# A change to a kernel

A Trainium2 kernel in Tile. Each change is traced through the code before it is run; then its result is given, and at the end why.

## The inputs

From the reference program:

~~~python
kernel_name = 'mk_adj_resnorm_d4_adj_64_5ce835'
~~~

The reference program's inputs, by name, type and shape:

~~~text
x: float32 [3327, 64]
adj: float32 [3327, 3327]
L0_gnn_t: float32 [1]
L1_gnn_att_W: float32 [128, 1]
L1_gnn_att_b: float32 [1]
L2_gnn_W: float32 [2, 128, 64]
L3_gnn_weight: float32 [64, 64]
L3_gnn_bias: float32 [64]
~~~

## The kernel

This version passes the check below. Parts that the changes do not touch are left out, as marked.

~~~python
from contextlib import ExitStack
import numpy as np
import concourse.bass as bass
import concourse.tile as tile
from concourse import mybir
from concourse.masks import make_identity
from concourse._compat import with_exitstack
F32 = mybir.dt.float32
BF16 = mybir.dt.bfloat16
I16 = mybir.dt.int16
I32 = mybir.dt.int32
AF = mybir.ActivationFunctionType
ALU = mybir.AluOpType
AX = mybir.AxisListType
PSUM = bass.MemoryType.PSUM
P = 128
N = 3327
NB = 26
NP = NB * P
D = 64
CW = 416
HALF = NP // 2
NBH = NB // 2
def slot(jb):
    return 2 * (jb % NBH) + jb // NBH
CPH = HALF // CW
QW = NP // 4
CPQ = QW // CW
EARLY = 4
LATE = 2
UNDER_WAY = 4
LN_EPS = 1e-5
MIN_NORM = 1e-15
ATANH_MAX = float(np.float32(1.0 - 1e-7))
MAX_NORM = 1.0 - 0.004
# ... lines 36 to 47 left out
AHEAD = 3
STEP = float(2**7)
# ... lines 50 to 63 left out
):
    nc = tc.nc
    const = ctx.enter_context(tc.tile_pool(name="const", bufs=1))
    small = ctx.enter_context(tc.tile_pool(name="small", bufs=2))
    xpool = ctx.enter_context(tc.tile_pool(name="xpool", bufs=2))
    early = ctx.enter_context(tc.tile_pool(name="early", bufs=1))
# ... lines 70 to 75 left out
    ident = const.tile([P, P], F32, name="ident")
    make_identity(nc, ident)
    lj = const.tile([P, NB, D], F32, name="lj")
# ... lines 79 to 87 left out
    ones = const.tile([P, 1], F32, name="ones")
# ... lines 89 to 99 left out
    warm = const.tile([P, 1], F32, name="warm_r")
    nc.scalar.activation(warm, ones, AF.Sqrt)
    kept = {}
    for jb in range(NB - 1, NB - EARLY - 1, -1):
        kept[jb] = early.tile([P, NP], F32, name=f"kept_{jb}")
# ... lines 105 to 108 left out
    w2_dg = const.tile([P, 4, P], F32, name="w2_dg")
    both_m = const.tile([P, 2 * P], F32, name="both_m")
    w3_dg = both_m[:, P:]
# ... lines 112 to 116 left out
    with nc.allow_non_contiguous_dma(reason="two short columns"):
        for h in range(2):
            rows = slice(h * D, (h + 1) * D)
# ... lines 120 to 131 left out
    tri_f = const.tile([P, P], F32, name="tri_f")
# ... lines 133 to 141 left out
    center = both_m[:, :P]
    nc.vector.memset(center, 0.0)
    for h in range(2):
        rows = slice(h * D, (h + 1) * D)
# ... lines 146 to 150 left out
    all_m = const.tile([P, P + 2], F32, name="all_m")
    nc.vector.tensor_copy(all_m[:, :P], ident)
    nc.vector.tensor_copy(all_m[:, P:], ident[:, D - 1 :: D])
    for h in range(2):
        rows, last = slice(h * D, (h + 1) * D), slice((h + 1) * D - 1, (h + 1) * D)
        nc.vector.tensor_scalar(all_m[rows, last], ident[rows, last], -1.0, None, ALU.add)
    but_last = const.tile([P, 2], F32, name="but_last")
# ... lines 158 to 160 left out
    tri = const.tile([P, P], BF16, name="tri")
    rest = const.tile([P, P], BF16, name="rest")
    def block(pool, jb, **kw):
        at = pool.tile([P, NP], F32, **kw)
        nc.sync.dma_start(at, adjT[jb * P : (jb + 1) * P, :])
        return at
    fours = [(g, min(4, NBH - g)) for g in range(0, NBH, 4)]
    threes = [(g, min(3, NBH - g)) for g in range(0, NBH, 3)]
    def bc(v, width=D):
        return v.unsqueeze(2).to_broadcast([P, NB, width])
    def stat(tag):
        return small.tile([P, NB], F32, tag=tag, name=tag)
    def dot(nat, a, b, tag):
        prod = nat.tile([P, NB, D], F32, tag="prod", name=f"prod_{tag}")
# ... lines 175 to 179 left out
        nc.vector.tensor_reduce(r, prod, axis=AX.X, op=ALU.add)
        return r
    def rsqrt(v, tag, w=NB):
        r0 = stat(f"{tag}_r0")[:, :w]
# ... lines 184 to 192 left out
    def layernorm(nat, h, xn):
        mean = stat("ln_mean")
        nc.vector.tensor_reduce(mean, h, axis=AX.X, op=ALU.add)
        nc.vector.tensor_scalar(mean, mean, 1.0 / D, None, ALU.mult)
        nc.vector.tensor_tensor(h, h, bc(mean), ALU.subtract)
        var = dot(nat, h, h, "ln_var")
        nc.vector.tensor_scalar(var, var, 1.0 / D, LN_EPS, ALU.mult, ALU.add)
        nc.vector.tensor_tensor(xn, h, bc(rsqrt(var, "ln")), ALU.mult)
    def to_columns(ps, src, width, dst, name):
        for g in range(0, NB, 4):
            n = min(4, NB - g)
            pt = ps.tile([P, 4 * P], F32, tag="pt", name=f"pt_{name}_{g}")
            for c in range(n):
                nc.tensor.transpose(pt[:width, c * P : (c + 1) * P], src[:, slot(g + c), :], ident)
            copy = nc.vector.tensor_copy if (g // 4) % 2 else nc.scalar.copy
            copy(dst[:width, g * P : (g + n) * P], pt[:width, : n * P])
    def by_half(v):
        return v.rearrange("p (n h) d -> p n h d", h=2)
    def stack_columns(ps, src, dst, name):
        pairs = by_half(src)
        for g in range(0, NBH, 4):
            n = min(4, NBH - g)
            pt = ps.tile([P, 4 * P], F32, tag="pt", name=f"pt_{name}_{g}")
            for c in range(n):
                nc.tensor.transpose(
                    pt[:, c * P : (c + 1) * P],
                    pairs[:, g + c].rearrange("p h d -> p (h d)"),
                    ident,
                )
            copy = nc.vector.tensor_copy if (g // 4) % 2 else nc.scalar.copy
            copy(dst[:, g * P : (g + n) * P], pt[:, : n * P])
    def to_rows(ps, src, width, name):
        per = 512 // width
        for g, n in ((0, 7), (7, 6), (13, 7), (20, 6)):
            pt = ps.tile([P, per, width], F32, tag="pr", name=f"pr_{name}_{g}")
            for c in range(n):
                nc.tensor.transpose(
                    pt[:, c, :], src[:width, (g + c) * P : (g + c + 1) * P], ident[:width, :width]
                )
            yield g, n, pt[:, :n, :]
    def layer_3_constants():
        nc.gpsimd.tensor_copy(tri, tri_f)
        nc.gpsimd.tensor_scalar(rest, tri_f, -1.0, -STEP, ALU.mult, ALU.add)
        nc.gpsimd.tensor_scalar(w3_dg, w3_dg, float(2**27), None, ALU.mult)
    def centred_weights(ps):
        pw = ps.tile([P, P], F32, name="pw_3")
# ... lines 239 to 245 stand in the diff
        l3m = None
        in_order = ctx.enter_context(ExitStack())
        in_order.enter_context(tc.manual_schedule(engines={mybir.EngineType.PE}))
        steps = [(h, jb) for h in range(2) for jb in range(NB - 1, -1, -1)]
        mask, ws = {}, {}
        def masks(q):
            nonlocal l3m
            if l3m is None:
                more_ctx.close()
                l3m = ctx.enter_context(
                    tc.tile_pool(name="l3m", bufs=AHEAD + 3, reuse_waits="tile")
# ... lines 257 to 260 left out
            half = slice(h * HALF, (h + 1) * HALF)
            if jb in kept:
                at = kept[jb][:, half]
            else:
                at = l3w.tile([P, HALF], F32, tag="ah", bufs=4, name=f"ah_{h}_{jb}")
                nc.sync.dma_start(at, adjT[jb * P : (jb + 1) * P, half])
            mask[q] = l3m.tile([P, HALF], BF16, tag="mask", name=f"mask_{h}_{jb}")
            nc.vector.tensor_scalar(mask[q], at, 0.0, None, ALU.not_equal)
        groups = fours
        def to_stack(ps, src, dst, g, n, copy, name):
            pt = ps.tile([P, 4 * P], F32, tag="pt", name=f"pt_{name}_{g}")
            for c in range(n):
                nc.tensor.transpose(
                    pt[:, c * P : (c + 1) * P],
                    by_half(src)[:, g + c].rearrange("p h d -> p (h d)"), ident,
                )
            copy(dst[:, g * P : (g + n) * P], pt[:, : n * P])
        def node_products(ps, hT, w, g, n, name):
            pt = ps.tile([P, 4, 2, D], F32, tag="pn", name=f"pn_{name}_{g}")
# ... lines 280 to 287 left out
        l3c = ctx.enter_context(
            tc.tile_pool(name="l3c", bufs=1, space=PSUM, side="right", reuse_waits="tile")
# ... lines 290 to 297 left out
        with tc.tile_pool(name="l2p", bufs=2, space=PSUM, reuse_waits="tile") as l2p:
            for k in range(2):
                hw = lj
                nxt = cols.tile([P, HALF], F32, tag="hT", name=f"hT_{k + 1}")
                begun = set()
                def turned(i):
                    to_stack(l2p, x2, hT, *groups[i], nc.scalar.copy, "x2")
                groups = fours if k else threes
                def top(i, copy=nc.vector.tensor_copy):
                    g, n = groups[i]
                    pn = node_products(l2p, hT, w2_dg[:, 2 * k, :], g, n, f"l2_{k}")
                    copy(by_half(hw)[:, g : g + n], pn)
                def bottom(c):
                    nc.tensor.matmul(
                        acc[c], w2_dg[:, 2 * k + 1, :], hT[:, c * CW : (c + 1) * CW],
                        start=c not in begun, stop=False, skip_group_check=True,
                    )
                    begun.add(c)
                def add(c, jb, last=False):
                    for h in range(2):
                        o = h * HALF + c * CW
                        nc.tensor.matmul(
                            acc[c][h * D : (h + 1) * D, :], hw[:, slot(jb), :],
                            blocks[jb][:, o : o + CW], start=c not in begun, stop=last,
# ... lines 322 to 324 left out
                stay = list(kept)
                if k:
                    stay.sort(key=lambda jb: jb >= NB - EARLY)
                n_end = 3 if k else 2
                stay, end = stay[:-n_end], stay[-n_end:]
                others = [jb for jb in range(NB) if jb not in kept and jb not in ready]
                share = -(-len(others) // len(stay))
                order = list(ready)
                if k:
                    order, others, share = order + others[:5], others[5:], 3
# ... lines 335 to 341 stand in the diff
                    turned(2)
                    top(1)
                    for c in range(CPH):
                        add(c, order[0])
                    turned(3)
                    top(2)
                    turned(4)
                    top(3)
                    for c in range(CPH):
                        add(c, order[1])
                    top(4)
                    for c in range(CPH):
                        bottom(c)
# ... lines 355 to 361 stand in the diff
                    top(1)
                    bottom(2)
                    for c in range(CPH - 1):
                        add(c, order[0])
                    top(2)
                    bottom(CPH - 1)
                    add(CPH - 1, order[0])
                    top(3)
                    order = order[1:]
                seen, held = {}, {}
                for i, jb in enumerate(order):
                    if jb not in blocks:
                        if len(seen) % (UNDER_WAY + 2) < 2 and (k == 0 or len(seen) < 2):
                            blocks[jb] = held[jb] = block(more, jb, tag="bt", name=f"bt_l2_{k}_{jb}")
                        else:
                            blocks[jb] = block(strm, jb, tag="at", name=f"at_l2_{k}_{jb}")
# ... lines 378 to 383 stand in the diff
                def chunk_end(c):
                    for jb in end:
                        add(c, jb, jb == end[-1])
                    nc.scalar.activation(nxt[:, c * CW : (c + 1) * CW], acc[c], AF.Tanh)
                if k:
                    break
                for c in range(CPH):
                    chunk_end(c)
                last = sorted(list(seen)[-UNDER_WAY - 2 :], key=lambda jb: jb not in held)
                ready = {jb: seen[jb] for jb in last}
                hT = nxt
        def count(c, mat, q, start):
            for e in range(2):
                of = slice((2 * c + e) * CW, (2 * c + e + 1) * CW)
                nc.tensor.matmul(
                    cnt[c][:, e, :], mat, mask[q][:, of], start=start,
                    stop=(mat is tri), skip_group_check=True,
                )
        def read(c, q, vector):
# ... lines 403 to 405 left out
            w = l3w.tile(
                [P, 2, CW], BF16, tag=f"w{c}", bufs=LEAD + GROUP + 2, name=f"w_{h}_{jb}_{c}"
# ... lines 408 to 413 left out
        def advance(c, q):
            if q + 1 >= len(steps):
                return
            first = steps[q + 1][1] == NB - 1
# ... lines 418 to 426 left out
        kept = {jb: at for jb, at in kept.items() if jb >= NB - EARLY}
        l3n = ctx.enter_context(tc.tile_pool(name="l3n", bufs=1, reuse_waits="tile"))
        hid = l3n.tile([P, NB, D], F32, name="hid")
        sq = l3n.tile([P, NB, D], F32, name="sq")
        var = stat("l_var")
# ... lines 432 to 434 left out
        l3w = ctx.enter_context(tc.tile_pool(name="l3w", bufs=2, reuse_waits="tile"))
# ... lines 436 to 438 left out
        both = {}
        def slots(i):
            g, n = parts[i]
            return slice(2 * g, 2 * (g + n))
# ... lines 443 to 449 left out
            pt = l3t.tile([P, 4, 2 * P], F32, tag="both", name=f"both_{i}")
# ... lines 451 to 458 left out
        def squares(i):
            nc.scalar.activation(halves(sq[:, slots(i)]), both[i][0], AF.Square, scale=0.125)
        def sums(i):
            nc.vector.tensor_reduce(var[:, slots(i)], sq[:, slots(i)], axis=AX.X, op=ALU.add)
        def roots(sl):
            v, y, t, p = (t[:, sl] for t in (var, y_all, e_all, p_all))
            tt, stt = nc.vector.tensor_tensor, nc.vector.scalar_tensor_tensor
# ... lines 466 to 492 left out
        def rest_of(i):
            sl = slots(i)
            nc.vector.tensor_tensor(rr[:, sl], rr[:, sl], s12[:, sl, 0, :], ALU.subtract)
        def other_parts(i):
            sl = slots(i)
            nc.scalar.copy(s12[:, sl, 1, :], rr[:, sl])
            nc.gpsimd.tensor_tensor(s3[:, sl], rr[:, sl], s12[:, sl, 1, :], ALU.subtract)
        with tc.tile_pool(name="l3t", bufs=2, space=PSUM, reuse_waits="tile") as l3t:
# ... lines 501 to 549 left out
        l3a = ctx.enter_context(
            tc.tile_pool(name="l3a", bufs=2, space=PSUM, reuse_waits="tile")
# ... lines 552 to 555 left out
        def products(q, c):
            h, jb = steps[q]
            first, last = jb == NB - 1, jb == 0
# ... lines 559 to 602 left out
        def store(queue, h, hh, s):
            o = h * HALF
            last = min(s.stop, (N - o) // P)
# ... lines 606 to 634 left out
        def last_out(h, accT):
# ... lines 636 to 655 left out
            rows = N - h * HALF - (NBH - 1) * P
            for s, queue in zip(parts, (nc.sync, nc.scalar, nc.sync)):
# ... lines 658 to 660 left out
                if store(queue, h, hh, s):
                    nc.scalar.dma_start(out[N - rows :], hh[:rows, NBH - 1])
# ... lines 663 to 683 left out
                    products(p, c)
                if q < len(steps):
                    advance(c, q)
                if turn:
                    next(first_out)
            if first_out is not None and not turn:
                next(first_out, None)
        last_out(1, sums_out(1))
# ... lines 692 to 699 stand in the diff
        )
        vq = l1.tile([P, 3, NB], F32, name="vq")
        rq = l1.tile([P, 2, NB], F32, name="rq")
        r2 = l1.tile([P, 2, NB], F32, name="r2")
        flag = l1.tile([1, 1], I32, name="flag")
        xc = xpool.tile([P, NB, D], F32, tag="x", name="xc")
        vec, sca = nc.vector.tensor_tensor, nc.vector.tensor_scalar
        stt = nc.vector.scalar_tensor_tensor
        with tc.tile_pool(name="l1a", bufs=1) as l1a, tc.tile_pool(
            name="l1ap", bufs=1, space=PSUM
        ) as l1ap:
# ... lines 711 to 713 left out
            xT = l1a.tile([P, HALF], F32, name="xT_0")
            idle = l1ap.tile([P, 4 * P], F32, name="idle")
            for _ in range(3):
                nc.tensor.matmul(idle, ident, center_4, start=True, stop=True)
            pw = l1ap.tile([P, 4], F32, name="pw")
            attw_c = l1a.tile([P, 4], F32, name="attw_c")
            halves = (slice(0, None, 2), slice(1, None, 2))
            for h in halves:
                nc.vector.tensor_reduce(sums[:, h], x0[:, h, :], axis=AX.X, op=ALU.add)
            for h in halves:
                stt(
                    xc[:, h, :], sums[:, h].unsqueeze(2).to_broadcast([P, NBH, D]), -1.0 / D,
                    x0[:, h, :], op0=ALU.mult, op1=ALU.add,
                )
            for h, c in zip(halves, (x0, xc)):
                nc.gpsimd.tensor_tensor(
                    lj[:, h, : D - 1], c[:, h, : D - 1],
                    c[:, h, D - 1 : D].to_broadcast([P, NBH, D - 1]), ALU.subtract,
                )
            pr = l1ap.tile([P, NBH, 2, 2], F32, name="pr")
            turned = []
            for i, g in enumerate(range(0, NBH, 4)):
                n = min(4, NBH - g)
                pt = l1ap.tile([P, 4 * P], F32, tag="pt", bufs=4, name=f"pt_x_{g}")
# ... lines 738 to 757 left out
            nc.vector.tensor_reduce(lows, low, axis=AX.X, op=ALU.add)
            root = l1a.tile([P, 2, NB], F32, name="root")
            n_low = l1ap.tile([1, 1], F32, name="n_low")
            for i, (g, n) in enumerate(turned):
                if i == 3:
                    nc.tensor.matmul(n_low, lows, ones, start=True, stop=True)
# ... lines 764 to 768 left out
                if i in (0, 3):
                    w = 2 if i else 4
                    nc.tensor.matmul(
                        idle[:, : w * P], ident, center_4[:, :w], start=True, stop=True
                    )
            nc.scalar.activation(root, vq[:, :2], AF.Sqrt)
            nc.scalar.activation(warm, ones, AF.Sigmoid)
            nc.vector.reciprocal(root, root)
            t = l1a.tile([P, 2, NB], F32, name="t")
            vec(t, vq[:, :2], root, ALU.mult)
            nc.vector.tensor_copy(flag, n_low)
            vec(t, t, root, ALU.mult)
            stt(r2, t, -3.0, root, op0=ALU.add, op1=ALU.mult)
            prs = pr.rearrange("p n h t -> p (n h) t")
            stt(lf, prs[:, :, 0], -0.5 * LOG_NORM, r2[:, 0], op0=ALU.mult, op1=ALU.mult)
            stt(rb, prs[:, :, 1], -0.5 * LOG_NORM, r2[:, 0], op0=ALU.mult, op1=ALU.mult)
            nc.vector.reciprocal(rq, vq[:, 1:])
            sca(rb, rb, attb_sb, None, ALU.add)
            sca(s, r2[:, 1], -0.45, None, ALU.mult)
            vec(g1, vq[:, 2], rq[:, 0], ALU.mult)
            vec(ga, vq[:, 1], rq[:, 1], ALU.mult)
            stt(inv_s, vq[:, 1], -0.5 / 0.9, r2[:, 1], op0=ALU.mult, op1=ALU.mult)
            sca(aa, g1, -1.0, 1.0, ALU.mult, ALU.add)
# ... lines 792 to 798 stand in the diff
                name="n1c", bufs=1, space=PSUM, reuse_waits="tile"
            ) as n1c, ExitStack() as pairs:
                first_ps = ExitStack()
# ... lines 802 to 808 stand in the diff
                lfT = n1.tile([NB, P], F32, name="lfT")
                lf_rows = dram.tile([NB, P], F32, name="lf_rows")
                xv = n1.tile([P, NB, D], F32, name="xv")
                lbh = lb.rearrange("p (h k) -> p h k", h=2)
                TW = [P, 2, CW]
                order = [
                    b + NBH * h
                    for g in (range(12, 8, -1), range(8, 4, -1), range(4, 0, -1), (0,))
# ... lines 817 to 819 left out
                def load(cp, jb):
                    of = slice(cp * 2 * CW, (cp + 1) * 2 * CW)
                    if jb in kept:
                        return kept[jb].rearrange("p (h k) -> p h k", h=2)[:, :, of]
                    at = n1w.tile([P, 2, 2 * CW], F32, tag="at", bufs=4, name=f"at1_{cp}_{jb}")
                    rows = adjT[jb * P : (jb + 1) * P, :].rearrange("p (h k) -> p h k", h=2)
                    nc.sync.dma_start(at, rows[:, :, of])
# ... lines 827 to 829 left out
                def attention(pair):
                    if pair >= len(tiles) // 2:
                        return
                    cp, jb, _ = tiles[2 * pair]
                    at, sl = load(cp, jb), slot(jb)
                    sg = n1w.tile([P, 2, 2 * CW], F32, tag="sg", name=f"sg_{pair}")
                    lbs = lbh[:, :, cp * 2 * CW : (cp + 1) * 2 * CW]
                    def sigmoid(of):
                        nc.scalar.activation(
                            sg[:, :, of], lbs[:, :, of], AF.Sigmoid, bias=rb[:, sl : sl + 1]
                        )
                    chunks = (slice(0, CW), slice(CW, 2 * CW))
# ... lines 842 to 850 left out
                def products(t):
# ... lines 852 to 856 left out
                    pq = n1q.tile([P, 2, 512], F32, tag="pq", name=f"pq_{t}")[:, :, :CW]
                    for h in range(2):
                        rows = slice(h * D, (h + 1) * D)
# ... lines 860 to 864 left out
                def linear(t):
                    if t >= len(tiles):
                        return
                    one = slice(slot(tiles[t][1]), slot(tiles[t][1]) + 1)
# ... lines 869 to 900 left out
                def left(pt, b, n):
                    for k in range(n):
                        sl = slot(b + k)
# ... lines 904 to 945 left out
                    pt = n1q.tile([P, 2, 512], F32, tag="pq", name=f"prep_{name}")
                    return [made(pt[:, k], *part) for k, part in enumerate(parts)]
                def made(pt, make, b, n):
                    dst, src = make(pt, b, n)
                    def copy(to=nc.scalar.copy):
                        to(dst, src)
                        if make is right and b < 9:
                            change_over(b, n)
                    return copy
                def rows_of_i(first, last):
                    sl = slice(2 * first, 2 * last)
# ... lines 957 to 961 left out
                def rows_of_sums(jb):
                    sl = slot(jb)
# ... lines 964 to 973 left out
                with tc.manual_schedule(
                    engines={
# ... lines 976 to 978 left out
                ):
                    copy = nc.vector.tensor_copy
# ... lines 981 to 1008 left out
                    n1q = pairs.enter_context(
                        tc.tile_pool(name="n1q", bufs=3, space=PSUM, reuse_waits="tile")
# ... lines 1011 to 1020 left out
                    for t in range(len(tiles)):
# ... lines 1022 to 1034 left out
                        if t == len(tiles) - 4:
                            of = slice(0, 2 * CW)
                            nc.gpsimd.tensor_tensor(xm[:, of], mT[:, of], ljT[0][:, of], ALU.mult)
                        if t == len(tiles) - 3:
                            pq = n1q.tile([P, 2, 512], F32, tag="pq", name="pq_early")
                            pm = pq[:, :, : 3 * (P + 2)].rearrange("p a (k w) -> p a k w", k=3)
                            for b in range(6):
                                nc.tensor.matmul(
                                    pm[:, b // 3, b % 3], mT[:, b * P : (b + 1) * P], all_m,
                                    start=True, stop=True,
                                )
                        if t == len(tiles) - 2:
                            nc.scalar.activation(
                                sq_e.rearrange("p (a k h) d -> p a k (h d)", a=2, k=3),
                                pm[..., :P], AF.Square,
                            )
# ... lines 1051 to 1071 stand in the diff
                    r = st(tag)
                    vec(r, a, b, op)
                    return r
                def lin(a, scale, shift, tag, op0=mul, op1=add):
                    r = st(tag)
                    sca(r, a, scale, shift, op0, op1)
                    return r
                def both(a, scalar, b, tag, op0, op1):
                    r = st(tag)
# ... lines 1081 to 1103 stand in the diff
                            pm[:, k], mT[:, (g + k) * P : (g + k + 1) * P], all_m,
# ... lines 1105 to 1138 stand in the diff
                ux = of(sub, gp, ka, "ux")
# ... lines 1140 to 1154 stand in the diff
                uy = of(mul, th, ux, "uy")
                y2 = of(mul, th, th, "y2")
                be = of(mul, th, g2, "be")
                y1 = lin(y2, 1.0, None, "y1", add, ALU.bypass)
                ca = both(uy, 2.0, y1, "ca", mul, add)
# ... lines 1160 to 1222 stand in the diff
            with tc.tile_pool(name="g0", bufs=1) as g0:
                nc.vector.tensor_copy(aa, dot(g0, x1, x1, "a"))
            sca(g1, aa, -1.0, 1.0, ALU.mult, ALU.add)
            xn2 = stat("xn2")
            sca(xn2, aa, MIN_NORM * MIN_NORM, None, ALU.max)
            nc.vector.tensor_copy(rxn, rsqrt(xn2, "xn"))
            vec(xn, xn2, rxn, ALU.mult)
            sca(gs, g1, MIN_NORM, None, ALU.max)
            sca(gs, gs, -256.0, None, ALU.mult)
            n2 = stat("n2")
            sca(n2, aa, MIN_DIST2, None, ALU.max)
            rn = rsqrt(n2, "pn")
            pn = stat("pn")
            vec(pn, n2, rn, ALU.mult)
            sca(pn, pn, ATANH_MAX, None, ALU.min)
            lm = stat("lm")
            nc.scalar.activation(lpn, pn, AF.Ln, bias=1.0, scale=1.0)
            nc.scalar.activation(lm, pn, AF.Ln, bias=1.0, scale=-1.0)
            vec(lpn, lpn, lm, ALU.subtract)
            vec(lpn, lpn, rn, ALU.mult)
            sca(lpn, lpn, 0.5, None, ALU.mult)
            with tc.tile_pool(name="g1", bufs=1) as gp:
                wl_neg = gp.tile([D, P], F32, name="wl_neg")
                nc.vector.memset(wl_neg, -1.0)
                sca(wl_neg, wl_neg, attw_sb[:, 0:1], None, ALU.mult)
                mT = gp.tile([D + 1, NP], F32, name="mTg")
                xv = gp.tile([P, NB, D + 1], F32, name="xvg")
                nrb = gp.tile([P, NB], F32, name="nrb")
                xrT = gp.tile([D + 2, NP], F32, name="xrT")
                xdT = gp.tile([D + 2, NP], F32, name="xdT")
                xeT = gp.tile([D + 2, NP], F32, name="xeT")
                lneg = gp.tile([P, NP], F32, name="lneg")
                a3 = aa.unsqueeze(2)
                with tc.tile_pool(name="g1a", bufs=1) as ga_, tc.tile_pool(
# ... lines 1257 to 1284 left out
                with tc.tile_pool(name="g1w", bufs=1) as gw, tc.tile_pool(
                    name="g1acc", bufs=1, space=PSUM
                ) as gacc, tc.tile_pool(name="g1p", bufs=2, space=PSUM) as gpp:
                    for q in range(NP // CW):
                        of = slice(q * CW, (q + 1) * CW)
                        acc = gacc.tile([D + 1, CW], F32, tag="acc", name=f"accg_{q}")
                        for jb in range(NB):
                            k = f"{q}_{jb}"
                            at = gw.tile([P, CW], F32, tag="at", bufs=2, name=f"atg_{k}")
# ... lines 1294 to 1313 left out
                            pq = gw.tile([P, CW], F32, tag="pq", name=f"pqg_{k}")
# ... lines 1315 to 1322 left out
                            st = gw.tile([P, CW], F32, tag="st", name=f"st_{k}")
# ... lines 1324 to 1338 left out
                with tc.tile_pool(name="g1t", bufs=2, space=PSUM) as gt:
                    for i, (g, n, pt) in enumerate(to_rows(gt, mT, D + 1, "m")):
                        copy = nc.vector.tensor_copy if i % 2 else nc.scalar.copy
                        copy(m[:, slot(g) : slot(g) + 2 * n - 1 : 2, :], pt)
        def any_end(m, x1, x2):
            with tc.tile_pool(name="l1e", bufs=1) as l1e:
                xm = dot(l1e, x1, m[:, :, :D], "xm")
# ... lines 1346 to 1356 left out
                u2 = dot(l1e, u, u, "u2")
# ... lines 1358 to 1361 left out
                th = stat("th")
# ... lines 1363 to 1366 left out
                y2 = dot(l1e, tmp, tmp, "y2")
                uy = dot(l1e, u, tmp, "uy")
                p1, ca, dn = stat("p1"), stat("ca"), stat("dn")
                nc.vector.tensor_scalar(p1, uy, 2.0, 1.0, ALU.mult, ALU.add)
                nc.vector.tensor_tensor(ca, p1, y2, ALU.add)
                nc.vector.tensor_tensor(dn, u2, y2, ALU.mult)
                nc.vector.tensor_tensor(dn, dn, p1, ALU.add)
                nc.vector.tensor_scalar(dn, dn, MIN_NORM, None, ALU.max)
                nc.vector.reciprocal(dn, dn)
# ... lines 1376 to 1378 left out
                nc.vector.tensor_tensor(u, u, bc(dn), ALU.mult)
                on2 = dot(l1e, u, u, "on2")
                nc.vector.tensor_scalar(on2, on2, MIN_NORM * MIN_NORM, None, ALU.max)
                pf = stat("pf")
                nc.vector.tensor_scalar(pf, rsqrt(on2, "on"), MAX_NORM, 1.0, ALU.mult, ALU.min)
                nc.vector.tensor_tensor(u, u, bc(pf), ALU.mult)
                nc.vector.tensor_tensor(u, u, x1, ALU.add)
                layernorm(l1e, u, x2)
        def blocks_ahead(arm):
            ahead_ctx = arm.enter_context(ExitStack())
            late = ahead_ctx.enter_context(
                tc.tile_pool(name="late", bufs=1, side="right", reuse_waits="tile")
            )
            strm = ahead_ctx.enter_context(
                tc.tile_pool(name="strm", bufs=UNDER_WAY, side="right", reuse_waits="tile")
            )
            all_kept, ready = dict(kept), {}
            for jb in range(UNDER_WAY):
                ready[jb] = block(strm, jb, tag="at", name=f"at_l2_0_{jb}")
            for jb in range(NB - EARLY - LATE, NB - EARLY):
                all_kept[jb] = block(late, jb, name=f"kept_{jb}")
            return all_kept, ready, ahead_ctx, strm
        x2 = xpool.tile([P, NB, D], F32, tag="x", name="x2")
        n_below = nc.values_load(flag[0:1, 0:1])
        with tc.If(n_below == 0) as norms:
# ... lines 1404 to 1416 stand in the diff
                with tc.tile_pool(name="g1m", bufs=1) as g1m:
                    m = g1m.tile([P, NB, D + 1], F32, name="m")
                    any_norm(m, x1)
                    layer_3_constants()
                    with tc.tile_pool(name="g3", bufs=1, space=PSUM) as g3:
# ... lines 1422 to 1428 stand in the diff
    xp = np.zeros((NP, D), np.float32)
    xp[:N] = np.asarray(x)
    adjT = np.zeros((NP, NP), np.float32)
    adjT[:N, :N] = np.asarray(adj).T
    arrays = {
        "in_x": xp,
        "in_adjT": adjT,
        "in_att_w": np.ascontiguousarray(L1_gnn_att_W),
# ... lines 1437 to 1442 left out
    args = [
        nc.dram_tensor(name, a.shape, mybir.dt.from_np(a.dtype), kind="ExternalInput").ap()
        for name, a in arrays.items()
# ... lines 1446 to 1451 left out
~~~

## The check

Each version is built for the chip and then run in the instruction-level simulator with its race detector on. The run must end, and the outputs must be finite and agree with the reference within bounds. A version can fail by a data race, a semaphore race, a deadlock, NaN or inf, wrong values, a read of memory that it has not written, or a refusal by the build. The simulator fills memory that was never written with NaN and refuses most reads of bytes that still belong to an earlier tile. Tile gives a tile its slot at its first write; tiles of one tag take their slots in the order in which the code first writes them, while other ready work may be reordered; a deadlock over slots is found when the kernel is built.

## Change 1, to the kernel above

~~~diff
--- before.py
+++ after.py
@@ -239,7 +239,7 @@
         nc.tensor.matmul(pw, center, w3_dg, start=True, stop=True)
         nc.scalar.copy(w3_dg, pw)
     @with_exitstack
-    def layers(ctx, x2, x3, kept, ready, ahead_ctx, strm):
+    def layers(ctx, x2, x3, begun_here, kept, ready, ahead_ctx, strm):
         cols = ctx.enter_context(tc.tile_pool(name="cols", bufs=2, reuse_waits="tile"))
         more_ctx = ExitStack()
         more = more_ctx.enter_context(tc.tile_pool(name="more", bufs=2, reuse_waits="tile"))
@@ -335,7 +335,7 @@
                 for i, jb in enumerate(stay):
                     order += [jb] + others[i * share : (i + 1) * share]
                 blocks = {**ready, **kept}
-                if k == 0:
+                if k == 0 and not begun_here:
                     turned(0)
                     turned(1)
                     top(0, nc.scalar.copy)
@@ -355,7 +355,7 @@
                     warm_t = small.tile([P, 1], F32, tag="warm", name="warm_t")
                     nc.scalar.activation(warm_t, ones, AF.Tanh)
                     order = order[2:]
-                else:
+                elif k:
                     top(0)
                     bottom(0)
                     bottom(1)
@@ -378,6 +378,19 @@
                         seen[jb] = blocks[jb]
                     for c in range(CPH):
                         add(c, jb)
+                    if k == 0 and begun_here:
+                        if i == 3:
+                            turned(0)
+                            turned(1)
+                        if i == 4:
+                            turned(2)
+                            turned(3)
+                            turned(4)
+                        if i == 5:
+                            for c in range(CPH):
+                                bottom(c)
+                            warm_t = small.tile([P, 1], F32, tag="warm", name="warm_t")
+                            nc.scalar.activation(warm_t, ones, AF.Tanh)
                     if k and jb in held and len(held) == 2:
                         for q in range(AHEAD + 3):
                             masks(q)
@@ -692,8 +705,9 @@
     with tc.tile_pool(name="l1", bufs=1) as l1:
         def l1_stat(name):
             return l1.tile([P, NB], F32, name=name)
-        aa, g1, ga, xn, rxn, gs, gs2, gk, lpn = (
-            l1_stat(name) for name in ("aa", "g1", "ga", "xn", "rxn", "gs", "gs2", "gk", "lpn")
+        aa, g1, ga, xn, rxn, gs, gs2, gk, lpn, aav = (
+            l1_stat(name)
+            for name in ("aa", "g1", "ga", "xn", "rxn", "gs", "gs2", "gk", "lpn", "aav")
         )
         s, inv_s, gas, dl, al, xf, lf, rb = (
             l1_stat(name) for name in ("s", "inv_s", "gas", "dl", "al", "xf", "lf", "rb")
@@ -792,7 +806,7 @@
             vec(gas, ga, s, ALU.mult)
             stt(lj[:, :, D - 1], aa, 1.0, inv_s, op0=ALU.add, op1=ALU.mult)
         in_order.close()
-        def near_sphere(mT, xm, sq_e, t_e):
+        def near_sphere(mT, ljT_0, xm, sq_e, t_e, p_e):
             with tc.tile_pool(name="n1", bufs=1, reuse_waits="tile") as n1, tc.tile_pool(
                 name="n1w", bufs=2, reuse_waits="tile"
             ) as n1w, tc.tile_pool(
@@ -802,7 +816,7 @@
                 n1p = first_ps.enter_context(
                     tc.tile_pool(name="n1p", bufs=1, space=PSUM, reuse_waits="tile")
                 )
-                ljT = [n1.tile([P, HALF], F32, name=f"ljT_{k}") for k in range(2)]
+                ljT = [ljT_0, n1.tile([P, HALF], F32, name="ljT_1")]
                 ri = mT.rearrange("p (n d) -> p n d", d=D)
                 riT = n1.tile([P, HALF], F32, name="riT")
                 lb = n1.tile([P, NP], F32, name="lb")
@@ -1051,21 +1065,27 @@
                             nc.scalar.copy(
                                 t_e.rearrange("p (a k h) -> p a k h", a=2, k=3), pm[..., P:]
                             )
-                    of = slice(2 * CW, 3 * CW)
-                    nc.gpsimd.tensor_tensor(xm[:, of], mT[:, of], ljT[0][:, of], ALU.mult)
-                    layer_3_constants()
+                            pe = n1q.tile([P, 2, 512], F32, tag="pq", name="pe_early")[:, 0, :12]
+                            for b in range(6):
+                                nc.tensor.matmul(
+                                    pe[:, 2 * b : 2 * b + 2], xm[:, b * P : (b + 1) * P], but_last,
+                                    start=True, stop=True,
+                                )
+                            nc.scalar.copy(p_e, pe)
                     nc.vector.tensor_scalar(gs, g1, MIN_NORM, -256.0, ALU.max, ALU.mult)
                     vec(gk, gs, ga, ALU.mult)
                     vec(gs2, gs, gs, ALU.mult)
                     stt(rxn, r2[:, 0], -0.5, inv_s, op0=ALU.mult, op1=ALU.mult)
                     vec(xn, aa, rxn, ALU.mult)
-        def near_end(mT, xm, sq_e, t_e, x2):
+                    sca(aav, aa, 1.0 / D, LN_EPS, ALU.mult, ALU.add)
+        def near_end(mT, ljT, xm, sq_e, t_e, p_e, x2):
             mul, add, sub = ALU.mult, ALU.add, ALU.subtract
             with tc.tile_pool(name="l1e", bufs=1) as l1e, tc.tile_pool(
-                name="l1t", bufs=1, space=PSUM
-            ) as l1t, tc.tile_pool(name="l1m", bufs=5, space=PSUM) as l1m:
-                prod = l1e.tile([P, NB, D], F32, name="prod_xm")
-                sqm = l1e.tile([P, NB, D], F32, name="prod_mm")
+                name="l1w", bufs=4, space=PSUM
+            ) as l1w, tc.tile_pool(name="l1t", bufs=1, space=PSUM) as l1t, tc.tile_pool(
+                name="l1m", bufs=3, space=PSUM
+            ) as l1m:
+                sqm = l1e.tile([P, 14, D], F32, name="sq_m")
                 def st(tag):
                     return l1e.tile([P, NB], F32, name=f"e_{tag}")
                 def of(op, a, b, tag):
@@ -1081,23 +1101,22 @@
                     stt(r, a, scalar, b, op0=op0, op1=op1)
                     return r
                 in_order = tc.manual_schedule(
-                    engines={mybir.EngineType.PE, mybir.EngineType.Activation, mybir.EngineType.DVE}
+                    engines={
+                        mybir.EngineType.PE, mybir.EngineType.Activation, mybir.EngineType.DVE,
+                        mybir.EngineType.Pool,
+                    }
                 )
                 in_order.__enter__()
-                gss = of(mul, gs, s, "gss")
-                gks = both(gk, -2.0, s, "gks", mul, mul)
-                aav = lin(aa, 1.0 / D, LN_EPS, "aav")
-                idle = l1t.tile([P, 512], F32, name="idle_e")
-                def awake(t):
-                    nc.tensor.matmul(
-                        idle[:NB, :], t, xc[:, :8].rearrange("p n d -> p (n d)"),
-                        start=True, stop=True,
-                    )
-                gt = st("gt")
-                p, q = st("p"), st("q")
-                nc.vector.tensor_reduce(q[:, :12], sq_e, axis=AX.X, op=add)
+                def halves_of(v):
+                    return v.rearrange("p (n h) d -> p n h d", h=2)
+                def flat(v):
+                    return v.rearrange("p n d -> p (n d)")
+                def one(v, sl, width=D):
+                    return v[:, sl].unsqueeze(2).to_broadcast([P, sl.stop - sl.start, width])
+                def slots(g, n):
+                    return slice(2 * g, 2 * (g + n))
                 pms = {}
-                def both_products(g, n):
+                def m_and_t(g, n):
                     pm = l1m.tile([P, 3, P + 2], F32, tag="pm", name=f"pm_{g}")[:, :n]
                     for k in range(n):
                         nc.tensor.matmul(
@@ -1105,34 +1124,73 @@
                             start=True, stop=True,
                         )
                     pms[g] = pm
-                for g, n in threes[2:]:
-                    both_products(g, n)
-                pe = l1t.tile([P, 9, 2], F32, name="pe")
-                for k in range(9):
-                    nc.tensor.matmul(
-                        pe[:, k], xm[:, k * P : (k + 1) * P], but_last, start=True, stop=True
-                    )
-                for g, n in threes[:2]:
-                    both_products(g, n)
-                for g, n in threes[2:]:
-                    m = pms[g][:, :, :P].rearrange("p n (h d) -> p n h d", h=2)
-                    nc.scalar.activation(by_half(sqm)[:, g : g + n], m, AF.Square)
-                    if g > 6:
-                        vec(by_half(prod)[:, g : g + n], m, by_half(xc)[:, g : g + n], mul)
-                vec(gt[:, :12], t_e, gk[:, :12], mul)
-                for g, n in threes[2:]:
-                    sl = slice(2 * g, 2 * (g + n))
+                def m_of(g):
+                    return pms[g][:, :, :P].rearrange("p n (h d) -> p n h d", h=2)
+                def m_out(g, n):
+                    nc.scalar.copy(halves_of(x2[:, slots(g, n)]), m_of(g))
+                def squares(g, n):
+                    sl = slice(2 * (g - 6), 2 * (g - 6 + n))
+                    nc.scalar.activation(halves_of(sqm[:, sl]), m_of(g), AF.Square)
+                def x_times_m(c):
+                    sl = slice(c * CW, (c + 1) * CW)
+                    vec(xm[:, sl], mT[:, sl], ljT[:, sl], mul)
+                pe = l1t.tile([P, 7, 2], F32, name="pe")
+                def p_of(first, last):
+                    for k in range(first, last):
+                        nc.tensor.matmul(
+                            pe[:, k - 6], xm[:, k * P : (k + 1) * P], but_last,
+                            start=True, stop=True,
+                        )
+                gt, q, k, ps = st("gt"), st("q"), st("k"), st("ps")
+                gp = st("gp")
+                def t_of(g, n):
+                    sl = slots(g, n)
                     vec(
                         gt[:, sl].rearrange("p (n h) -> p n h", h=2), pms[g][:, :, P:],
                         gk[:, sl].rearrange("p (n h) -> p n h", h=2), mul,
                     )
-                nc.vector.tensor_reduce(p[:, 18:], prod[:, 18:], axis=AX.X, op=add)
-                nc.vector.tensor_reduce(q[:, 12:], sqm[:, 12:], axis=AX.X, op=add)
-                nc.vector.tensor_copy(p[:, :18], pe.rearrange("p n h -> p (n h)"))
-                k = of(mul, p, gks, "k")
+                def in_bank(name):
+                    return l1w.tile([P, 4 * P], F32, tag="w", name=name)
+                x_times_m(2)
+                gss = of(mul, gs, s, "gss")
+                gks = both(gk, -2.0, s, "gks", mul, mul)
+                x_times_m(3)
+                m_and_t(6, 3)
+                m_and_t(9, 3)
+                m_and_t(12, 1)
+                p_of(6, 9)
+                p_of(9, NBH)
+                squares(6, 3)
+                squares(9, 3)
+                squares(12, 1)
+                nc.scalar.activation(w3_dg, w3_dg, AF.Copy, scale=float(2**27))
+                nc.vector.tensor_reduce(q[:, :12], sq_e, axis=AX.X, op=add)
+                vec(gt[:, :12], t_e, gk[:, :12], mul)
+                vec(k[:, :12], p_e, gks[:, :12], mul)
+                vec(gp[:, :12], p_e, gss[:, :12], mul)
+                vec(ps[:, :12], p_e, s[:, :12], mul)
+                for g, n in ((6, 3), (9, 3), (12, 1)):
+                    t_of(g, n)
+                nc.vector.tensor_reduce(q[:, 12:18], sqm[:, :6], axis=AX.X, op=add)
+                nc.vector.tensor_reduce(q[:, 18:], sqm[:, 6:], axis=AX.X, op=add)
+                late = pe.rearrange("p n h -> p (n h)")
+                vec(k[:, 12:], late, gks[:, 12:], mul)
+                vec(gp[:, 12:], late, gss[:, 12:], mul)
                 vec(k, k, gt, add)
-                gp = of(mul, p, gss, "gp")
-                vec(p, p, s, mul)
+                vec(ps[:, 12:], late, s[:, 12:], mul)
+                first = in_bank("first_w")
+                nc.tensor.transpose(first[:, :P], all_m[:, :P], ident)
+                nc.tensor.matmul(
+                    first[:, P : 2 * P], center, w2_dg[:, 0, :], start=True, stop=True
+                )
+                nc.tensor.matmul(first[:, 2 * P : 3 * P], center, w3_dg, start=True, stop=True)
+                all_mT, w_m, w_x = (
+                    l1e.tile([P, P], F32, name=name) for name in ("all_mT", "w_m", "w_x")
+                )
+                rows_63 = st("rows_63")[:, :1]
+                vec(rows_63, but_last[:, :1], but_last[:, 1:], add)
+                nc.scalar.copy(all_mT, first[:, :P])
+                nc.scalar.activation(w_x, first[:, P : 2 * P], AF.Copy, scale=rows_63)
                 ka = of(mul, k, aa, "ka")
                 gq = of(mul, gs2, q, "gq")
                 u2 = both(gp, -2.0, ka, "u2", mul, add)
@@ -1140,15 +1198,25 @@
                 vec(u2, u2, k, mul)
                 vec(ux, ux, rxn, mul)
                 vec(u2, u2, gq, add)
-                awake(u2)
-                centred_weights(l1t)
                 th = lin(u2, -1.0, -MIN_NORM, "th", add, ALU.min)
                 g2 = lin(u2, -1.0, 1.0, "g2")
                 nc.vector.reciprocal(th, th)
                 vec(g2, g2, rxn, mul)
                 vec(th, th, xn, mul)
-                awake(th)
                 arg, th = th, st("tanh")
+                second = in_bank("second_w")
+                nc.tensor.matmul(second[:, :P], all_mT, w2_dg[:, 0, :], start=True, stop=True)
+                xs = [in_bank(f"x_w_{g}") for g, _ in fours[:2]]
+                def times(pt, rows, w, g, n):
+                    for i in range(n):
+                        nc.tensor.matmul(
+                            pt[:, i * P : (i + 1) * P], rows[:, (g + i) * P : (g + i + 1) * P], w,
+                            start=True, stop=True,
+                        )
+                def x_out(pt, g, n):
+                    nc.scalar.copy(flat(lj[:, slots(g, n)]), pt[:, : n * P])
+                times(xs[0], ljT, w_x, *fours[0])
+                times(xs[1], ljT, w_x, *fours[1])
                 nc.scalar.activation(th, arg, AF.Tanh, scale=-1.0)
                 warm_e = st("warm")
                 nc.scalar.activation(warm_e[:, :1], ones, AF.Sqrt)
@@ -1160,63 +1228,75 @@
                 vec(y2, y2, u2, mul)
                 ck = of(mul, ca, k, "ck")
                 al = of(mul, ca, gs, "al")
+                dn = lin(y2, 1.0, None, "dn", add, ALU.bypass)
                 vec(be, be, ck, sub)
-                alp = of(mul, al, p, "alp")
+                alp = of(mul, al, ps, "alp")
+                al2 = of(mul, al, al, "al2")
                 bea = of(mul, be, aa, "bea")
-                al2 = of(mul, al, al, "al2")
+                stt(dn, uy, 2.0, dn, op0=mul, op1=add)
+                vec(al2, al2, q, mul)
                 n2 = both(alp, 2.0, bea, "n2", mul, add)
-                vec(al2, al2, q, mul)
+                sca(dn, dn, MIN_NORM, None, ALU.max)
                 vec(n2, n2, be, mul)
                 vec(alp, alp, bea, add)
+                vec(dn, dn, dn, mul)
                 vec(n2, n2, al2, add)
-                awake(n2)
-                root = lin(n2, MIN_NORM * MIN_NORM, None, "root", ALU.max, ALU.bypass)
-                dn = lin(y2, 1.0, None, "dn", add, ALU.bypass)
-                stt(dn, uy, 2.0, dn, op0=mul, op1=add)
-                sca(dn, dn, MIN_NORM, None, ALU.max)
-                def rsqrt2(v, tag):
-                    r0 = st(f"{tag}_r")
+                root = both(n2, 1.0 / MAX_NORM**2, dn, "root", mul, ALU.max)
+                nc.scalar.copy(w_m, second[:, :P])
+                nc.scalar.copy(w3_dg, first[:, 2 * P : 3 * P])
+                def table_root(v, tag):
+                    r0, r = st(f"{tag}_s"), st(f"{tag}_r")
                     nc.scalar.activation(r0, v, AF.Sqrt)
-                    awake(v)
-                    nc.vector.reciprocal(r0, r0)
-                    t = of(mul, v, r0, f"{tag}_t")
-                    vec(t, t, r0, mul)
-                    stt(t, t, -3.0, r0, op0=add, op1=mul)
-                    return t
-                r0 = st("rdn")
-                nc.vector.reciprocal(r0, dn)
-                on = rsqrt2(root, "on")
-                f = both(on, -0.5 * MAX_NORM, r0, "f", mul, ALU.min)
-                vec(n2, n2, f, mul)
-                vec(al, al, f, mul)
-                stt(n2, alp, 2.0, n2, op0=mul, op1=add)
-                vec(be, be, f, mul)
-                vec(n2, n2, f, mul)
-                sca(be, be, 1.0, None, add)
-                stt(n2, n2, 1.0 / D, aav, op0=mul, op1=add)
+                    nc.vector.reciprocal(r, r0)
+                    return r0, r
+                r0, r = table_root(root, "on")
+                x_out(xs[0], *fours[0])
+                x_out(xs[1], *fours[1])
+                for g, n in ((6, 3), (9, 3), (12, 1)):
+                    m_out(g, n)
+                rest_x = in_bank("x_w_8")
+                times(rest_x, ljT, w_x, *fours[2])
+                m_and_t(0, 3)
+                last_x = in_bank("x_w_12")
+                times(last_x, ljT, w_x, *fours[3])
+                m_and_t(3, 3)
+                hv = of(mul, root, aav, "hv")
+                stt(hv, n2, 1.0 / D, hv, op0=mul, op1=add)
+                vec(r, root, r, mul)
+                vec(r, r, r0, add)
+                var = of(mul, r, alp, "var")
+                stt(var, var, 1.0 / D, hv, op0=mul, op1=add)
+                stt(be, r, 0.5, be, op0=mul, op1=add)
+                r0, t = table_root(var, "ln")
+                x_out(last_x, *fours[3])
+                x_out(rest_x, *fours[2])
+                m_out(0, 3)
+                m_out(3, 3)
+                mw = [in_bank(f"m_w_{g}") for g, _ in fours]
+                for (g, n), pt in zip(fours, mw):
+                    times(pt, mT, w_m, g, n)
                 vec(be, be, s, mul)
-                r = rsqrt2(n2, "ln")
-                stt(be, r, -0.5, be, op0=mul, op1=mul)
-                stt(al, r, -0.5, al, op0=mul, op1=mul)
-                awake(al)
-                bx = l1e.tile([P, NB, D], F32, name="bx")
-                rows = [slice(2 * g, 2 * (g + n)) for g, n in threes]
-                def one(v, sl):
-                    return v[:, sl].unsqueeze(2).to_broadcast([P, sl.stop - sl.start, D])
-                for sl in rows[:2]:
-                    nc.gpsimd.tensor_tensor(bx[:, sl], xc[:, sl], one(be, sl), mul)
-                for sl in rows[2:]:
-                    for k in range(sl.start, sl.stop):
-                        nc.scalar.activation(bx[:, k], xc[:, k], AF.Copy, scale=be[:, k : k + 1])
-                def halves_of(v):
-                    return v.rearrange("p (n h) d -> p n h d", h=2)
-                ms = [pm[:, :, :P].rearrange("p n (h d) -> p n h d", h=2) for _, pm in sorted(pms.items())]
-                vec(ms[0], ms[0], halves_of(one(al, rows[0])), mul)
-                for i, sl in enumerate(rows):
-                    if i + 1 < len(rows):
-                        vec(ms[i + 1], ms[i + 1], halves_of(one(al, rows[i + 1])), mul)
-                    vec(halves_of(x2[:, sl]), ms[i], halves_of(bx[:, sl]), add)
+                n_r = of(mul, var, t, "n_r")
+                vec(n_r, n_r, t, mul)
+                stt(n_r, n_r, -3.0, t, op0=add, op1=mul)
+                alpha, beta = dl, xf
+                stt(alpha, n_r, -0.5, al, op0=mul, op1=mul)
+                stt(beta, n_r, -0.5, be, op0=mul, op1=mul)
+                for b, g, n in ((0, 0, 1), (0, 1, 3), (3, 12, 1), (1, 4, 4), (2, 8, 4)):
+                    sl = slots(g, n)
+                    pt = mw[b].rearrange("p (n d) -> p n d", d=D)
+                    pt = pt[:, sl.start - 8 * b : sl.stop - 8 * b]
+                    vec(pt, pt, one(alpha, sl), mul)
+                    vec(lj[:, sl], lj[:, sl], one(beta, sl), mul)
+                    vec(lj[:, sl], lj[:, sl], pt, add)
+                for g, n in threes:
+                    sl = slots(g, n)
+                    vec(x2[:, sl], x2[:, sl], one(alpha, sl), mul)
+                    vec(xc[:, sl], xc[:, sl], one(beta, sl), mul)
+                    vec(x2[:, sl], x2[:, sl], xc[:, sl], add)
                 in_order.__exit__(None, None, None)
+                nc.gpsimd.tensor_copy(tri, tri_f)
+                nc.gpsimd.tensor_scalar(rest, tri_f, -1.0, -STEP, ALU.mult, ALU.add)
         def any_norm(m, x1):
             keep((NB - 3, NB - 4))
             vec(x1, xc, bc(s), ALU.mult)
@@ -1404,13 +1484,15 @@
             with ExitStack() as arm:
                 with tc.tile_pool(name="n1m", bufs=1) as n1m:
                     mT = n1m.tile([P, HALF], F32, name="mT")
+                    ljT_0 = n1m.tile([P, HALF], F32, name="ljT_0")
                     sq_e = n1m.tile([P, 12, D], F32, name="sq_e")
                     t_e = n1m.tile([P, 12], F32, name="t_e")
-                    xm = x2.rearrange("p n d -> p (n d)")[:, : 3 * CW]
-                    near_sphere(mT, xm, sq_e, t_e)
+                    p_e = n1m.tile([P, 12], F32, name="p_e")
+                    xm = x2.rearrange("p n d -> p (n d)")
+                    near_sphere(mT, ljT_0, xm, sq_e, t_e, p_e)
                     blocks = blocks_ahead(arm)
-                    near_end(mT, xm, sq_e, t_e, x2)
-                layers(x2, xc, *blocks)
+                    near_end(mT, ljT_0, xm, sq_e, t_e, p_e, x2)
+                layers(x2, xc, True, *blocks)
         with norms.Else():
             with ExitStack() as arm:
                 x1 = xc
@@ -1422,7 +1504,7 @@
                         centred_weights(g3)
                     blocks = blocks_ahead(arm)
                     any_end(m, x1, x2)
-                layers(x2, xc, *blocks)
+                layers(x2, xc, False, *blocks)
 def kernel(x, adj, L0_gnn_t, L1_gnn_att_W, L1_gnn_att_b, L2_gnn_W, L3_gnn_weight, L3_gnn_bias):
     import concourse.bacc as bacc
     from concourse.bass_utils import run_bass_kernel_spmd
~~~

### Trace

1. Hunks in order.
- `layers` gains `begun_here`. With it, the k == 0 opening (`turned`, `top`, `bottom`) is skipped, and `turned(0..4)`, `bottom(c)` and `warm_t` move into the loop at i = 3, 4, 5. Touches `hT`, tag "pt" in `l2p`, `acc`, `begun`.
- `aav` becomes an `l1` tile.
- `near_sphere` takes `ljT_0` and `p_e`. It adds `pe_early` (tag "pq", `n1q`), drops the third `xm` product and `layer_3_constants()`, and writes `aav`.
- `near_end`: PSUM pools become `l1w` (4), `l1t` (1), `l1m` (3). `sqm` is [P, 14, D]. Pool joins the manual schedule.
- The body is rebuilt: `x_times_m`, `p_of`, the weights `all_mT`, `w_m`, `w_x`, seven-plus tiles of tag "w", products into `lj` and `x2`, new root arithmetic, `tri` and `rest` at the end.
- Callers: `xm` covers all of `x2`; `ljT_0` and `p_e` live in `n1m`; True and False are passed.

2. PSUM space in `near_end`. Tag "w" is [P, 512] fp32, 2 KiB, one bank, times 4. `l1t` holds only `pe` now, since `centred_weights(l1t)` and `idle_e` are gone: 1 bank. Tag "pm" is 3 × 130 × 4 = 1560 bytes, 3 banks. The total is 8, which fits the 8 banks.

3. Slots of tag "w" (4), by first write: `first`, `second`, `xs[0]`, `xs[1]`, `rest_x`, `last_x`, `mw[0..3]`.
- `rest_x` needs one free slot. `first` is last read by `nc.scalar.copy(w3_dg, first[...])`, and `second` by `nc.scalar.copy(w_m, ...)`. Both come before `table_root(root, "on")` on ScalarE and depend on no later PE work.
- `xs[0]` and `xs[1]` are freed by the two `x_out` calls, so `last_x`, `mw[0]` and `mw[1]` find slots.
- `mw[2]` and `mw[3]` wait for `x_out(last_x)` and `x_out(rest_x)`. Those follow the Sqrt of `var`, which needs only VectorE work written earlier. The readers of `mw` come near the end on VectorE. No cycle forms.

4. Slots of tag "pm" (3). `pm_6`, `pm_9`, `pm_12` fill them. `m_and_t(0, 3)` needs `pm_6` released: `squares`, `t_of` and `m_out(6, 3)` are all written before it. `m_and_t(3, 3)` needs `pm_9` in the same way. `m_out(0, 3)` and `m_out(3, 3)` read the new entries. Does `m_out(6, 3)` wait on something behind `m_and_t(0, 3)`? It overwrites `x2`, whose earlier readers are the `p_of` matmuls, ahead of `m_and_t(0, 3)` on PE. The order resolves.

5. `xm` aliases `x2`: 26 × 64 = 1664 = HALF columns. Columns 0:832 are written at `t == len(tiles) - 4`. `pe_early` reads b = 0..5, columns 0:768, at `len(tiles) - 2`: written. `x_times_m(2)` writes 832:1248 and `x_times_m(3)` 1248:1664. `p_of` reads k = 6 (768:896) to k = 12 (1536:1664), all covered. `pe[:, k - 6]` runs 0..6 in a size of 7; `late` has 14 columns for `k[:, 12:]`, 26 − 12 = 14.

6. `pe_early`: six matmuls with `start=True` into one bank, columns 2b:2b+2. The Trainium skill, "PSUM — Partial Sum Buffer", states that the first-matmul flag clears written-bits and not data, so single matmuls into disjoint columns keep their results. The same holds for `first`, `xs`, `mw`. With `bufs=3`, `pq_early` and `pe_early` are both released by ScalarE reads in trip `len(tiles) - 2`. Whether that trip makes other "pq" tiles is left out.

7. Coverage of statistics. `sqm` slots 0:6, 6:12, 12:14 come from g = 6, 9, 12; `q[:, 12:18]` reads `sqm[:, :6]` and `q[:, 18:]` reads `sqm[:, 6:]`, 8 wide. `gt`, `k`, `gp`, `ps` are written in [:12] and [12:] before any whole read. `aav` is written at the end of `near_sphere`, and read in `hv`. The comprehension variable `name` and the loop `k` inside helper functions do not disturb the tile `k`.

8. `w3_dg`. The scale by 2^27 is now a ScalarE copy in place, then `first[:, 2P:3P]` = center × `w3_dg`, then the copy back. It is scaled once in each arm, as the Else arm keeps `layer_3_constants`. `tri` and `rest` are written after the schedule closes, before `layers`.

9. Final loop indices. (b, g, n) = (0, 0, 1): slots 0:2, `pt` 0:2. (0, 1, 3): 2:8. (3, 12, 1): slots 24:26, `pt` 0:2, and `mw[3]` has columns 0:128 written. (1, 4, 4): 8:16 → 0:8. (2, 8, 4): 16:24 → 0:8. All 26 slots of `lj` are covered. Each VectorE instruction has at most one PSUM tensor input, and PSUM writes are fp32.

10. The algebra of `lj`. `top` computed x2 × W with x2 = alpha·m + beta·xc. The matmul gives lhsT.T @ rhs. `second` = `all_mT`.T @ W = all_m @ W, so mT.T @ `w_m` = m @ W. For x: `ljT` rows hold differences from the last column for d < 63, with row 63 holding another quantity. `center` = I − 1/D is symmetric and removes a constant shift, so with row 63 zeroed, ljT.T @ (mask · center @ W) = xc @ W. `rows_63` supplies the mask if `but_last` is per-half ones without the last row, as its use in p requires. The half with differences of `x0` equals that of `xc`. The lines filling `but_last`, `center` and `ljT[0]` are left out; the passing use p = sum of ljT·mT over d < 63 fits this layout.

11. The root arithmetic. Old: f = min(MAX/√n2, 1/dn). New: `root` = max(n2/MAX², dn²) = R², R = 1/f. `r` = root/r0 + r0 = 2R by one Newton step. Old variance times R²: n2/D + 2·alp·R/D + aav·R². New: `hv` = root·aav + n2/D, `var` = r·alp/D + hv. These match. `be` + 0.5·r = be + R, the old (be·f + 1) times R. The factor R cancels against √var. `alpha` and `beta` agree with the old `al` and `be`. `dl` and `xf` are written whole before being read; their other uses are left out.

12. `layers` with `begun_here`. k == 0 takes neither branch, so `order` keeps all 26 blocks. `add` for c not in `begun` needs `start=True` for both halves and then `begun.add(c)`; the old k == 0 path also called `add(c, order[0])` before `bottom(c)`, though lines 322 to 324 are left out. Halves 0:64 and 64:128 lie in different quadrants, so one start does not clear the other's bits. At i = 5 `bottom(c)` accumulates with `start=False`. `turned(0..4)` over `threes` covers blocks 0..12, so `hT` is whole before `bottom`. `lj` is read as `hw` after step 9 fills it. The `order[2:]` cut goes together with the two early add rounds.

13. SBUF: `ljT_0` moves to `n1m`, 6656 bytes held longer, while `prod_xm`, `bx` and part of `sqm` go, about 16 KiB, against 1.5 KiB of new weights. The `near_sphere` peak is nearly unchanged.

14. Weighing. No certain fault appears in the printed lines. The riskiest new access is the reuse of "w" banks by `mw[2]` and `mw[3]`, closed by `x_out(last_x, ...)` and `x_out(rest_x, ...)` standing before them in the fixed order. Remaining risk lies in unseen lines around `but_last` and the "pq" slots, and in the full 8-bank budget. The forecast is a pass.

Verdict before the run: it passes the check (chance of passing: 66 in 100).

### Result

The version passed the check.

## Why change 1 passed

A near version deadlocked:

~~~text
DeadlockException: Deadlock detected!
Tile pm_0_2070 (needed by I-2071, InstMatmult from kernel.py::1122) is waiting for a slot of tag 'pm' of pool 'l1m' (bufs=3); all of that tag's slots are held by pm_12_1950, pm_6_1942, pm_9_1946.
Tile at_l2_0_6_2270 (needed by I-2271, InstDMACopy from kernel.py::165) is waiting for a slot of tag 'at' of pool 'strm' (bufs=4); all of that tag's slots are held by at_l2_0_0_1903, at_l2_0_1_1905, at_l2_0_2_1907, at_l2_0_3_1909.
If the tiles on a line above must be live at the same time, raise bufs= for their tag or give some of them another tag.
  line 1528, in kernel: with tile.TileContext(nc) as tc:
~~~

From that version to this one:

~~~diff
--- before.py
+++ after.py
@@ -1253,4 +1253,6 @@
                 x_out(xs[0], *fours[0])
                 x_out(xs[1], *fours[1])
+                for g, n in ((6, 3), (9, 3), (12, 1)):
+                    m_out(g, n)
                 rest_x = in_bank("x_w_8")
                 times(rest_x, ljT, w_x, *fours[2])
@@ -1269,4 +1271,6 @@
                 x_out(last_x, *fours[3])
                 x_out(rest_x, *fours[2])
+                m_out(0, 3)
+                m_out(3, 3)
                 mw = [in_bank(f"m_w_{g}") for g, _ in fours]
                 for (g, n), pt in zip(fours, mw):
@@ -1286,6 +1290,4 @@
                     vec(lj[:, sl], lj[:, sl], one(beta, sl), mul)
                     vec(lj[:, sl], lj[:, sl], pt, add)
-                for g, n in ((6, 3), (9, 3), (12, 1), (0, 3), (3, 3)):
-                    m_out(g, n)
                 for g, n in threes:
                     sl = slots(g, n)
~~~

The tightest place is tag "pm" in `l1m`, cut to `bufs=3` while five tiles are made. `pm_6`, `pm_9` and `pm_12` fill the slots, so `m_and_t(0, 3)` and `m_and_t(3, 3)` each need one released. From the code: a slot is freed only after the tile's last access, here its last reader, and `tc.manual_schedule` fixes the order on PE and ScalarE. That reader must therefore not depend on PE work behind the waiting matmul. The line that ensures this is `for g, n in ((6, 3), (9, 3), (12, 1)): m_out(g, n)`, placed before `m_and_t(0, 3)`.

In the near version all five `m_out` calls stood after the alpha/beta loop. The message shows `pm_0_2070` waiting while `pm_12_1950`, `pm_6_1942` and `pm_9_1946` hold every slot. It does not name the whole cycle. The fixed order in the printed code closes one: `m_out(6, 3)` queues on ScalarE behind `x_out(last_x, *fours[3])`, which needs `times(last_x, ...)`, which PE issues after the blocked `m_and_t(0, 3)`. The 'at' line is likely a consequence, as the `add` matmuls of `layers` that read those four blocks never run. The later place of `m_out(0, 3)` and `m_out(3, 3)` frees nothing that another "pm" tile needs. The deadlock was found at build, so no program resulted. This version on a chip: not run.

The trace in hindsight. Step 4 decided it: `squares`, `t_of` and `m_out(6, 3)` stand before `m_and_t(0, 3)`, the order that the near version lacked.

Step 13 is right in "about 16 KiB": `prod_xm` 6656 plus `bx` 6656 plus 12 × 64 × 4 = 3072 of `sqm` give 16384 bytes. Step 12 is false in "`order` keeps all 26 blocks": `stay, end = stay[:-n_end], stay[-n_end:]` takes 2 blocks out at k == 0, so `order` holds 24 (4 of `ready`, 4 of `stay`, 16 of `others`), and `chunk_end` adds the other 2. Step 14 named the "w" banks as the riskiest reuse, while the near version deadlocked on tag "pm".

Steps 6, 10, 11 and 12 rested partly on left-out lines: any other "pq" allocations of that trip, the filling of `but_last`, `center` and `ljT[0]`, other uses of `dl` and `xf`, and the end of `add`. Step 13 formed no total. The pass settles these and the 8-bank budget for the build and the simulator, and nothing about the chip.

To carry over. When a change lowers `bufs` of a PSUM tag below the number of its tiles inside `tc.manual_schedule`, list each tile's last reader. Check that this reader does not queue behind work that depends on matmuls issued after the one waiting for the slot.
